# A change to a kernel

A Trainium2 kernel in raw Bass. Each change is traced through the code before it is run; then its result is given, and at the end why.

## The inputs

From the reference program:

~~~python
kernel_name = 'mk_seq_postln_d1_jaxref_r8_3568e0'
~~~

The reference program's inputs, by name, type and shape:

~~~text
L0_attn_x: float32 [2, 1024, 128]
L0_attn_Wq: float32 [128, 128]
L0_attn_bq: float32 [128]
L0_attn_Wk: float32 [128, 128]
L0_attn_bk: float32 [128]
L0_attn_Wv: float32 [128, 128]
L0_attn_bv: float32 [128]
L0_attn_Wo: float32 [128, 128]
L0_attn_bo: float32 [128]
L0_attn_Wpk: float32 [128, 128]
L0_attn_bpk: float32 [128]
L0_attn_Wpq: float32 [128, 128]
L0_attn_bpq: float32 [128]
L0_attn_rel_emb: float32 [128, 128]
L0_ffn_W1: float32 [8, 128, 256]
L0_ffn_b1: float32 [8, 256]
L0_ffn_W3: float32 [8, 128, 256]
L0_ffn_b3: float32 [8, 256]
L0_ffn_W2: float32 [8, 256, 128]
L0_ffn_b2: float32 [8, 128]
L0_ffn_Wg: float32 [128, 8]
L0_ffn_bg: float32 [8]
L0_ffn_Wf: float32 [128, 128]
L0_ffn_bf: float32 [128]
~~~

## The kernel

This version passes the check below. Parts that the changes do not touch are left out, as marked.

~~~python
import concourse.bass as bass
from concourse import mybir
from contextlib import ExitStack
F32 = mybir.dt.float32
BF16 = mybir.dt.bfloat16
F32R = mybir.dt.float32r
ALU = mybir.AluOpType
ACT = mybir.ActivationFunctionType
AX_X = mybir.AxisListType.X
B, T, D = 2, 1024, 128
H, DK = 16, 8
P = 128
NT = T // P
UNITS = B * H
S = 128
HALF = S // 2
ROWS = 48
NEAR = 3 * P
QH = 512
SCALE = 1.0 / 24.0 ** 0.5
LOW = -3.0e38
NE, HID = 8, 256
EPS = 1e-5
B_L, A_L, B_R, A_R, BASE_ROWS, M_ROW, T_ROWS = 48, 51, 54, 57, 60, 64, 66
Q_ORDER, K_ORDER = (0, 0, 0, 1, 1, 2), (0, 1, 2, 0, 1, 0)
SLOTS_BEFORE, SLOTS_AFTER = 2, 2
WARM_UP = 80
def head_mask(nc, pool, mask, sem, done):
    nc.gpsimd.memset(mask[:], 1.0).then_inc(sem, 1)
    pool.wait_ge(sem, done + 1)
    nc.gpsimd.affine_select(out=mask[:], in_=mask[:], compare_op=ALU.is_ge, fill=0.0, base=0,
                            pattern=[[-DK, H]], channel_multiplier=1).then_inc(sem, 1)
    pool.wait_ge(sem, done + 2)
    nc.gpsimd.affine_select(out=mask[:], in_=mask[:], compare_op=ALU.is_ge, fill=0.0, base=DK - 1,
                            pattern=[[DK, H]], channel_multiplier=-1).then_inc(sem, 1)
    pool.wait_ge(sem, done + 3)
def load_parts(sp, scratch, u, order, dst, done):
    if order is Q_ORDER:
        for r0, reps, part in ((0, 3, 0), (24, 2, 1), (40, 1, 2)):
            sp.dma_start(dst[r0:r0 + 8 * reps], bass.AP(scratch, (u * 3 + part) * DK * T,
                                                        [[0, reps], [T, DK], [1, T]])).then_inc(done, 16)
    else:
        for r0, parts in ((0, 3), (24, 2), (40, 1)):
            sides = [[0, 2]] if len(dst.shape) == 3 else []
            sp.dma_start(dst[r0:r0 + 8 * parts], bass.AP(scratch, u * 3 * DK * T,
                                                         [[T, parts * DK]] + sides + [[1, T]])).then_inc(done, 16)
def prologue(nc, a, scr, keep):
    ctx = ExitStack()
    with ctx:
        def sb(name, shape, dt=F32):
            return ctx.enter_context(nc.sbuf_tensor(name, shape, dt))
        def sem(name):
            return ctx.enter_context(nc.semaphore(name))
        x_sb = keep["xb"]
        w_sb = sb("w_sb", [P, 6, D])
        rel_sb = sb("rel_sb", [P, D])
        bias = sb("bias", [P, 4])
        bv_row = sb("bv_row", [P, D])
        xT = sb("xT", [P, B * T])
        wT = sb("wT", [P, 5, D])
        relT = sb("relT", [P, 2, S])
        turn = sb("turn", [P, S])
        qk = sb("qk", [P, 2, B * T])
        rest = sb("rest", [P, 3, T])
        room = keep["probs"][:].rearrange("p n q -> p (n q)").bitcast(BF16)
        parts = [room[:, w * 3 * B * T:(w + 1) * 3 * B * T].rearrange("p (k t) -> p k t", k=3) for w in range(2)]
        pos = sb("pos", [P, 2, S])
        posrel = sb("posrel", [P, 2 * S])
        posrest = sb("posrest", [P, 2 * S])
        posparts = sb("posparts", [P, 3, 2 * S], BF16)
        ends = sb("ends", [P, 2, 2 * H])
        far = sb("far", [P, T])
        farparts = room[:, 6 * B * T:6 * B * T + 3 * T].rearrange("p (k t) -> p k t", k=3)
        zrow = room[0:6, 6 * B * T + 3 * T:6 * B * T + 4 * T]
        zeros = sb("zeros", [P, S])
        hmask = sb("hmask", [P, H])
        ps = [ctx.enter_context(nc.psum_tensor(f"pp{i}", [P, QH], F32)) for i in range(8)]
        x_in, w_in, b_in, brow_in = sem("x_in"), sem("w_in"), sem("b_in"), sem("brow_in")
        masks, turned = sem("masks"), sem("turned")
        ident_ready, zero_ready = sem("ident_ready"), sem("zero_ready")
        pe_bank, copied = sem("pe_bank"), sem("copied")
        first_part, rest_done, second_part = sem("first_part"), sem("rest_done"), sem("second_part")
        split, pos_split = sem("split"), sem("pos_split")
        ends_set = sem("ends_set")
        tab_out, tab_in, rows_set = sem("tab_out"), sem("tab_in"), sem("rows_set")
        dve = sem("dve")
        v_done = sem("v_done")
        stored = sem("stored")
        block = ctx.enter_context(nc.Block())
        CHUNKS = [(0, 0), (1, 0), (0, 1), (2, 0), (1, 1)]
        W_T, QK0, POS, QK1, FAR_AT, V_AT, STEPS = 4, 6, 10, 11, 15, 17, 21
        def table_rows(queue, which, order, done):
            for r, part in enumerate(order):
                src = bass.AP(scr["tab"], part * P * 2 * S + which * S, [[2 * S, DK], [DK * 2 * S, H], [1, S]])
                queue.dma_start(keep["tab"][8 * r:8 * r + 8, which, :, :], src).then_inc(done, 16)
        @block.sync
        def _(sp):
            xv = a["L0_attn_x"].rearrange("b (t p) d -> p (b t) d", p=P)
            for g in range(4):
                sp.dma_start(x_sb[:, 4 * g:4 * g + 4, :], xv[:, 4 * g:4 * g + 4, :]).then_inc(x_in, 16)
            for i, n in enumerate(["Wq", "Wk", "Wv", "Wpk", "Wpq", "Wo"]):
                sp.dma_start(w_sb[:, i, :], a["L0_attn_" + n]).then_inc(w_in, 16)
            sp.dma_start(rel_sb[:], a["L0_attn_rel_emb"]).then_inc(w_in, 16)
            for i, n in enumerate(["bq", "bk", "bpk", "bpq"]):
                sp.dma_start(bias[:, i:i + 1], a["L0_attn_" + n].unsqueeze(1)).then_inc(b_in, 16)
            sp.wait_ge(zero_ready, 1)
            sp.dma_start(bass.AP(scr["ring"], S, [[2 * S, P], [P * 2 * S, 4 * NT], [1, S]]),
                         zeros[:].unsqueeze(1).to_broadcast([P, 4 * NT, S])).then_inc(stored, 16)
            def store_chunk(c):
                which, b = CHUNKS[c]
                sp.wait_ge(split, c + 1)
                if which == 2:
                    sp.dma_start(scr["far"][:], farparts).then_inc(keep["far_stored"], 16)
                    return
                for part in range(3):
                    dst = bass.AP(scr[("qparts", "kparts")[which]], (b * H * 3 + part) * DK * T,
                                  [[3 * DK * T, H], [T, DK], [1, T]])
                    sp.dma_start(dst, parts[which][:, part, b * T:(b + 1) * T])\
                        .then_inc(keep["parts_stored"][b], 16)
            store_chunk(0)
            sp.wait_ge(pos_split, 1)
            for part in range(3):
                sp.dma_start(scr["tab"][part], posparts[:, part, :]).then_inc(tab_out, 16)
            store_chunk(1)
            sp.wait_ge(tab_out, 48)
            table_rows(sp, 0, K_ORDER, stored)
            sp.wait_ge(keep["parts_stored"][0], 16 * 6)
            load_parts(sp, scr["qparts"], 0, Q_ORDER, keep["rawq"][0], keep["raw_in"][0])
            load_parts(sp, scr["kparts"], 0, K_ORDER, keep["rawk"][0], keep["raw_in"][0])
            store_chunk(2)
            store_chunk(3)
            store_chunk(4)
            sp.wait_ge(rows_set, 3)
            for dst in (keep["kst"][B_R:B_R + 6, :, 0, :], keep["kst"][B_L:B_L + 6, :, 1, :],
                        keep["qst"][BASE_ROWS:M_ROW, :, :]):
                rows = dst.shape[0]
                sp.dma_start(dst, zrow[0:rows, :].unsqueeze(1).to_broadcast([rows, 4, T])).then_inc(keep["rows_in"], 16)
            sp.wait_ge(stored, 16 * (1 + 6))
        @block.gpsimd
        def _(pool):
            nc.gpsimd.memset(turn[:], 0.0).then_inc(turned, 1)
            pool.wait_ge(turned, 1)
            nc.gpsimd.affine_select(out=turn[:], in_=turn[:], compare_op=ALU.not_equal, fill=1.0,
                                    base=-S, pattern=[[1, S]], channel_multiplier=1).then_inc(turned, 1)
            pool.wait_ge(turned, 2)
            nc.gpsimd.affine_select(out=turn[:], in_=turn[:], compare_op=ALU.not_equal, fill=1.0,
                                    base=0, pattern=[[1, S]], channel_multiplier=1).then_inc(turned, 1)
            nc.gpsimd.memset(keep["ident"][:], 0.0).then_inc(masks, 1)
            pool.wait_ge(masks, 1)
            nc.gpsimd.affine_select(out=keep["ident"][:], in_=keep["ident"][:], compare_op=ALU.not_equal, fill=1.0,
                                    base=0, pattern=[[-1, P]], channel_multiplier=1).then_inc(ident_ready, 1)
            nc.gpsimd.memset(zeros[:], 0.0).then_inc(zero_ready, 1)
            pool.dma_start(bv_row[:], a["L0_attn_bv"].partition_broadcast(P)).then_inc(brow_in, 16)
            pool.dma_start(keep["bo_row"][:], a["L0_attn_bo"].partition_broadcast(P)).then_inc(brow_in, 16)
            head_mask(nc, pool, hmask, masks, 1)
            nc.gpsimd.memset(keep["identb"][:], 0.0).then_inc(masks, 1)
            pool.wait_ge(masks, 5)
            nc.gpsimd.affine_select(out=keep["identb"][:], in_=keep["identb"][:], compare_op=ALU.not_equal, fill=1.0,
                                    base=0, pattern=[[-1, P]], channel_multiplier=1).then_inc(masks, 1)
            nc.gpsimd.memset(keep["cmask"][:], 1.0).then_inc(masks, 1)
            pool.wait_ge(masks, 7)
            nc.gpsimd.affine_select(out=keep["cmask"][:], in_=keep["cmask"][:], compare_op=ALU.is_ge, fill=0.0,
                                    base=-S, pattern=[[1, S]], channel_multiplier=1).then_inc(masks, 1)
            nc.gpsimd.memset(keep["pmask"][:], 1.0).then_inc(masks, 1)
            pool.wait_ge(masks, 9)
            for half, bound in ((0, HALF), (1, HALF + S)):
                m = keep["pmask"][half * HALF:(half + 1) * HALF, :]
                nc.gpsimd.affine_select(out=m, in_=m, compare_op=ALU.is_ge, fill=0.0,
                                        base=bound - 1 - half * HALF, pattern=[[-1, S]],
                                        channel_multiplier=-1).then_inc(masks, 1)
                pool.wait_ge(masks, 10 + half)
            nc.gpsimd.memset(zrow, 0.0).then_inc(rows_set, 1)
            nc.gpsimd.memset(keep["kst"][:], 1.0).then_inc(rows_set, 1)
            nc.gpsimd.memset(keep["qst"][:], 1.0).then_inc(rows_set, 1)
            pool.wait_ge(tab_out, 48)
            table_rows(pool, 1, Q_ORDER, tab_in)
            pool.wait_ge(tab_in, 16 * 6)
        @block.tensor
        def _(pe):
            pe.wait_ge(ident_ready, 1)
            step = 0
            def bank():
                if step >= 8:
                    pe.wait_ge(copied, step - 7)
                return ps[step % 8]
            for g in range(4):
                pe.wait_ge(x_in, 64)
                o = bank()
                for i in range(4):
                    last = nc.tensor.transpose(o[:, i * P:(i + 1) * P], x_sb[:, 4 * g + i, :], keep["ident"][:])
                last.then_inc(pe_bank, 1)
                step += 1
            pe.wait_ge(w_in, 7 * 16)
            pe.wait_ge(turned, 3)
            for g in range(2):
                o = bank()
                for i in range(4):
                    src = rel_sb[:] if g == 1 and i >= 2 else w_sb[:, 4 * g + i, :]
                    perm = turn[:] if g == 1 and i == 3 else keep["ident"][:]
                    last = nc.tensor.transpose(o[:, i * P:(i + 1) * P], src, perm)
                last.then_inc(pe_bank, 1)
                step += 1
            def project(bb):
                nonlocal step
                for which in range(2):
                    for g in (2 * bb, 2 * bb + 1):
                        o = bank()
                        nc.tensor.matmul(o[:], wT[:, which, :], xT[:, g * QH:(g + 1) * QH], start=True, stop=True)\
                            .then_inc(pe_bank, 1)
                        step += 1
            pe.wait_ge(copied, QK0)
            project(0)
            o = bank()
            nc.tensor.matmul(o[:, 0:S], wT[:, 3, :], relT[:, 0, :], start=True, stop=True)
            nc.tensor.matmul(o[:, S:2 * S], wT[:, 4, :], relT[:, 1, :], start=True, stop=True).then_inc(pe_bank, 1)
            step += 1
            project(1)
            pe.wait_ge(ends_set, 1)
            pe.wait_ge(copied, FAR_AT)
            for g in range(2):
                o = bank()
                for bb in range(B):
                    for which in range(2):
                        r0 = 4 * H * bb + 2 * H * which
                        last = nc.tensor.matmul(o[r0:r0 + 2 * H, :], ends[:, which, :],
                                                qk[:, which, bb * T + g * QH:bb * T + (g + 1) * QH],
                                                start=True, stop=True)
                last.then_inc(pe_bank, 1)
                step += 1
            for g in range(4):
                o = bank()
                for i in range(4):
                    last = nc.tensor.matmul(o[:, i * P:(i + 1) * P], xT[:, (4 * g + i) * P:(4 * g + i + 1) * P],
                                            wT[:, 2, :], start=True, stop=True)
                last.then_inc(pe_bank, 1)
                step += 1
            assert step == STEPS
        def chunk_src(which, b):
            return far[:] if which == 2 else qk[:, which, b * T:(b + 1) * T]
        def chunk_part(which, b, part):
            return (farparts if which == 2 else parts[which])[:, part, b * T:(b + 1) * T]
        @block.scalar
        def _(act):
            copies = [0]
            def evacuate(step):
                act.wait_ge(pe_bank, step + 1)
                o = ps[step % 8]
                if step < 4:
                    nc.scalar.activation(xT[:, step * QH:(step + 1) * QH], o[:], ACT.Copy).then_inc(copied, 1)
                elif step == 4:
                    nc.scalar.activation(wT[:, 0:4, :].rearrange("p a b -> p (a b)"), o[:], ACT.Copy).then_inc(copied, 1)
                elif step == 5:
                    nc.scalar.activation(wT[:, 4, :], o[:, 0:P], ACT.Copy)
                    nc.scalar.activation(keep["woT"][:], o[:, P:2 * P], ACT.Copy)
                    nc.scalar.activation(relT[:].rearrange("p a s -> p (a s)"), o[:, 2 * P:4 * P], ACT.Copy)\
                        .then_inc(copied, 1)
                elif step == POS:
                    nc.scalar.activation(pos[:, 0, :], o[:, 0:S], ACT.Identity, bias=bias[:, 2:3])
                    nc.scalar.activation(pos[:, 1, :], o[:, S:2 * S], ACT.Identity, bias=bias[:, 3:4]).then_inc(copied, 1)
                elif step < FAR_AT:
                    bb, i = (0, step - QK0) if step < POS else (1, step - QK1)
                    which, g = i // 2, 2 * bb + i % 2
                    nc.scalar.activation(qk[:, which, g * QH:(g + 1) * QH], o[:], ACT.Identity,
                                         bias=bias[:, which:which + 1]).then_inc(copied, 1)
                else:
                    g = step - FAR_AT
                    nc.scalar.activation(far[:, g * QH:(g + 1) * QH], o[:], ACT.Copy).then_inc(copied, 1)
                copies[0] += 1
            def first(c):
                act.wait_ge(copied, copies[0])
                nc.scalar.activation(chunk_part(*CHUNKS[c], 0), chunk_src(*CHUNKS[c]), ACT.Copy).then_inc(first_part, 1)
            def second(c):
                act.wait_ge(rest_done, c + 1)
                nc.scalar.activation(chunk_part(*CHUNKS[c], 1), rest[:, c % 3, :], ACT.Copy).then_inc(second_part, 1)
            for step in range(QK0):
                evacuate(step)
            act.wait_ge(b_in, 64)
            evacuate(6)
            evacuate(7)
            first(0)
            evacuate(8)
            evacuate(9)
            first(1)
            evacuate(POS)
            second(0)
            evacuate(11)
            evacuate(12)
            first(2)
            second(1)
            evacuate(13)
            evacuate(14)
            second(2)
            evacuate(15)
            evacuate(16)
            first(3)
            first(4)
            second(3)
            second(4)
        @block.vector
        def _(v):
            count = [0]
            def step(ins):
                count[0] += 1
                ins.then_inc(dve, 1)
                v.wait_ge(dve, count[0])
            def rest_parts(src, rem, out, done):
                step(nc.vector.tensor_tensor(rem, src, out[0], ALU.subtract))
                step(nc.vector.tensor_copy(out[1], rem))
                nc.vector.tensor_tensor(out[2], rem, out[1], ALU.subtract).then_inc(done, 1)
            def rest_of(c):
                v.wait_ge(first_part, c + 1)
                if c >= 3:
                    v.wait_ge(split, c - 2)
                nc.vector.tensor_tensor(rest[:, c % 3, :], chunk_src(*CHUNKS[c]), chunk_part(*CHUNKS[c], 0),
                                        ALU.subtract).then_inc(rest_done, 1)
            def third(c):
                v.wait_ge(rest_done, c + 1)
                v.wait_ge(second_part, c + 1)
                nc.vector.tensor_tensor(chunk_part(*CHUNKS[c], 2), rest[:, c % 3, :], chunk_part(*CHUNKS[c], 1),
                                        ALU.subtract).then_inc(split, 1)
# ... lines 321 to 347 left out
def attention(nc, a, scr, keep):
    ctx = ExitStack()
    with ctx:
        def sb(name, shape, dt=F32):
            return ctx.enter_context(nc.sbuf_tensor(name, shape, dt))
        def sem(name):
            return ctx.enter_context(nc.semaphore(name))
        ident, identb = keep["ident"], keep["identb"]
        tab = keep["tab"]
        qst, kst = ([keep[n][:, i] for i in range(4)] for n in ("qst", "kst"))
        rawq, rawk = keep["rawq"], keep["rawk"]
        vst = [sb(f"vst{i}", [P, NT, 32]) for i in range(2)]
# ... lines 360 to 372 left out
        nat = [ctx.enter_context(nc.psum_tensor(f"nat{i}", [P, T], F32)) for i in range(2)]
        tps = [ctx.enter_context(nc.psum_tensor(f"tps{i}", [P, QH], F32)) for i in range(2)]
        pv = ctx.enter_context(nc.psum_tensor("pv", [P, QH], F32))
        misc = ctx.enter_context(nc.psum_tensor("misc", [P, QH], F32))
# ... lines 377 to 392 left out
        LOADS = 3 + 3 + 2 + 2
        RAW_LOADS = 6
        def near_cols(t):
            return max(0, (t - 1) * P), min(T, (t + 2) * P)
        def far_pieces(t):
            lo, hi = near_cols(t)
            return [(i + 1, c0, c1) for i, (c0, c1) in enumerate(((0, lo), (hi, T))) if c1 > c0]
        FAR = [sum(len(far_pieces(t)) for t in range(n)) for n in range(NT + 1)]
        def slots():
            return range(-SLOTS_BEFORE, UNITS + SLOTS_AFTER)
        def unit(u):
            return 0 <= u < UNITS
        def rel_count(u, kind):
            return 2 * (u - 1) + kind + 1
        def t_tiles(s, t):
            u, i = (s - 1, t - 3) if t >= 3 else (s - 2, t + 5)
            return (u, (2 * i, 2 * i + 1)) if unit(u) else (u, ())
        PV_AT = {5: (1, 0), 7: (1, 1), 1: (2, 2), 3: (2, 3)}
        FIN_AT = 4
        MT_AT = 1
        RAW_AT = {2: 0, 3: 1, 5: 2, 6: 3}
        EARLY = SLOTS_BEFORE
        SUB_AT = {0: (0, 1), 1: (2, 3), 2: (4, 5), 3: (6, 7)}
        block = ctx.enter_context(nc.Block())
        @block.sync
        def _(sp):
            sp.wait_ge(keep["parts_stored"][0], 16 * 6)
            for s in slots():
                u = s + 2
                if u == H:
                    sp.wait_ge(keep["parts_stored"][1], 16 * 6)
                if unit(u) and u > 0:
                    i = u % 2
                    if u >= 2:
                        sp.wait_ge(raw_done, 4 * (u - 1))
                    load_parts(sp, scr["qparts"], u, Q_ORDER, rawq[i], raw_in[i])
                    load_parts(sp, scr["kparts"], u, K_ORDER, rawk[i], raw_in[i])
                u = s + 1
                if u == 0:
                    sp.wait_ge(keep["far_stored"], 16)
                if unit(u):
                    i = u % 4
                    if u >= 4:
                        sp.wait_ge(t_done, 16 * (u - 3))
                    done = unit_in[i]
                    load_parts(sp, scr["qparts"], u, Q_ORDER, qst[i], done)
                    load_parts(sp, scr["kparts"], u, K_ORDER, kst[i], done)
                    for kind, dst in enumerate((qst[i][A_L:A_L + 3], qst[i][A_R:A_R + 3], kst[i][B_L:B_L + 3, 0],
                                                kst[i][B_R:B_R + 3, 1])):
                        row = ((u // H) * 4 + kind) * H + u % H
                        sp.dma_start(dst, bass.AP(scr["far"], row * 3 * T, [[T, 3], [1, T]])).then_inc(done, 16)
                u = s + 1
                if unit(u):
                    i = u % 2
                    ring = i * 2 * NT * P * 2 * S
                    if u >= 2:
                        sp.wait_ge(skew_in[i], 32 * (u // 2))
                    for kind in range(2):
                        if u == 0:
                            sp.wait_ge(rel_early, kind + 1)
                        else:
                            sp.wait_ge(rel_done, rel_count(u, kind))
                        dst = bass.AP(scr["ring"], ring + kind * NT * P * 2 * S, [[2 * S, P], [P * 2 * S, NT], [1, S]])
                        sp.dma_start(dst, raw[i][:, kind, :, :]).then_inc(skew_out[kind], 16)
                    if u >= 2:
                        sp.wait_ge(near_done, NT * (u - 1))
                        sp.wait_ge(nat_done, NT * (u - 1))
                    for kind in range(2):
                        sp.wait_ge(skew_out[kind], 16 * (u + 1))
                        src = bass.AP(scr["ring"], ring + kind * NT * P * 2 * S,
                                      [[2 * S - 1, P], [P * 2 * S, NT], [1, 2 * S]])
                        sp.dma_start(skew[i][:, kind, :, HALF:HALF + 2 * S], src).then_inc(skew_in[i], 16)
        @block.gpsimd
        def _(pool):
            for i in range(2):
                for c in (0, NEAR - HALF):
                    nc.gpsimd.memset(skew[i][:, :, :, c:c + HALF].rearrange("p a t c -> p (a t) c"), 0.0)\
                        .then_inc(zeroed, 1)
            for i in range(2):
                nc.gpsimd.memset(vst[i][:], 0.0).then_inc(v_zero, 1)
            pool.wait_ge(v_zero, 2)
            for i in range(2):
                nc.gpsimd.memset(vst[i][:, :, DK:DK + 1], 1.0).then_inc(v_ones, 1)
            def set_v(u):
                if u >= 2:
                    pool.wait_ge(pv_done, 4 * (u - 1))
                else:
                    pool.wait_ge(v_ones, 2)
                b, h = u // H, u % H
                nc.gpsimd.tensor_copy(vst[u % 2][:, :, 0:DK], keep["v"][:, b * NT:(b + 1) * NT, h * DK:(h + 1) * DK])\
                    .then_inc(v_set, 1)
            for s in slots():
                u = s + 2
                if not unit(u):
                    if unit(s):
                        set_v(s)
                    if s == UNITS:
                        nc.gpsimd.tensor_tensor(keep["xb"][:], keep["xb"][:],
                                                keep["bo_row"][:].unsqueeze(1).to_broadcast([P, B * NT, D]),
                                                ALU.add).then_inc(xb_done, 1)
                    continue
                r = raw[u % 2]
                for kind in range(2):
                    if kind == 1 and unit(s):
                        set_v(s)
                    if u == 0:
                        continue
                    pool.wait_ge(raw_copied, 4 * u + 2 * kind + 2)
                    if rel_count(u, kind) >= 2:
                        pool.wait_ge(rel_done, rel_count(u, kind) - 1)
                    mask, col = ((keep["cmask"], S - 1), (keep["pmask"], 0))[kind]
                    for t in range(NT):
                        last = nc.gpsimd.tensor_scalar(fix[:, t, :], mask[:], r[:, kind, t, col:col + 1], 0.0,
                                                       ALU.mult, ALU.add)
                    last.then_inc(fix_done, 1)
                    pool.wait_ge(fix_done, rel_count(u, kind))
                    nc.gpsimd.tensor_tensor(r[:, kind], r[:, kind], fix[:], ALU.subtract).then_inc(rel_done, 1)
        @block.tensor
        def _(pe):
            def natural(u, t):
                n = NT * u + t
                if n == 0:
                    pe.wait_ge(zeroed, 4)
                    pe.wait_ge(keep["rows_in"], 16 * 3)
                if t == 0:
                    pe.wait_ge(unit_in[u % 4], 16 * LOADS * (u // 4 + 1))
                    if u == 0:
                        for _ in range(WARM_UP):
                            nc.tensor.matmul(nat[0][:, 0:2 * S], identb[:], keep["cmask"][:].bitcast(BF16),
                                             start=True, stop=True)
                    pe.wait_ge(skew_in[u % 2], 32 * (u // 2 + 1))
                if n >= 2:
                    pe.wait_ge(near_done, n - 1)
                    pe.wait_ge(far_done, FAR[NT] * ((n - 2) // NT) + FAR[(n - 2) % NT + 1])
                o, q, k = nat[t % 2], qst[u % 4], kst[u % 4]
                pk = skew[u % 2][:, 1]
                edge = min(t * P + HALF, T)
                started = set()
                for side, c0, c1 in ((0, 0, edge), (1, edge, T)):
                    for b0 in (0, QH):
                        l, r = max(c0, b0), min(c1, b0 + QH)
                        if r > l:
                            nc.tensor.matmul(o[:, l:r], q[0:BASE_ROWS, t * P:(t + 1) * P], k[0:BASE_ROWS, side, l:r],
                                             start=b0 not in started, stop=False, skip_group_check=True)
                            started.add(b0)
                for kt, p1, x0 in ((t - 1, P, 2 * P), (t, P, P), (t + 1, HALF, 0)):
                    if 0 <= kt < NT:
                        c = kt * P
                        last = nc.tensor.matmul(o[:, c:c + p1], pk[0:p1, kt, x0:x0 + P], ident[0:p1, 0:p1],
                                                start=False, stop=True, is_transpose=True, skip_group_check=True)
                last.then_inc(nat_done, 1)
            def transposed(u, n):
                kt, half = n // 2, n % 2
                g = 16 * u + n
                if g >= 2:
                    pe.wait_ge(exp_done, g - 1)
                elif g == 0:
                    pe.wait_ge(raw_copied, 4 * EARLY)
                pe.wait_ge(sub_done, NT * u + min(NT, kt + 2))
                o, q, k = tps[n % 2], qst[u % 4], kst[u % 4]
                G = near[u % 2]
                h0, h1 = half * QH, (half + 1) * QH
                first, last = True, None
                n0, n1 = max(h0, (kt - 1) * P), min(h1, kt * P + P + HALF)
                for side, c0, c1 in ((1, h0, min(h1, (kt - 1) * P)), (0, max(h0, kt * P + P + HALF), h1)):
                    if c1 > c0:
                        last = nc.tensor.matmul(o[:, c0 - h0:c1 - h0], k[0:T_ROWS, side, kt * P:(kt + 1) * P],
                                                q[0:T_ROWS, c0:c1], start=first, stop=False, skip_group_check=True)
                        first = False
                if n1 > n0:
                    for qt, p1, x0 in ((kt - 1, P, 2 * P), (kt, P, P), (kt + 1, HALF, 0)):
                        c = qt * P
                        if h0 <= c < h1 and 0 <= qt < NT:
                            last = nc.tensor.matmul(o[:, c - h0:c - h0 + p1], G[0:p1, qt, x0:x0 + P],
                                                    ident[0:p1, 0:p1], start=first, stop=True,
                                                    is_transpose=True, skip_group_check=True)
                            first = False
                last.then_inc(t_done, 1)
            for s in slots():
                for t in range(NT):
                    if unit(s):
                        natural(s, t)
                    if t == MT_AT and unit(s - 1):
                        u = s - 1
                        pe.wait_ge(m_done, u + 1)
                        if unit(s + 1):
                            pe.wait_ge(raw_copied, 4 * (s + 2))
                        elif unit(s - 3):
                            pe.wait_ge(fin_done, s - 2)
                        nc.tensor.transpose(misc_b[0:2 * NT, 0:P], mparts[:].rearrange("p a t -> p (a t)"), identb[:])\
                            .then_inc(mT_done, 1)
                    u, tiles = t_tiles(s, t)
                    if tiles and tiles[0] == 0:
                        pe.wait_ge(m_rows, 16 * (u + 1))
                    for n in tiles:
                        transposed(u, n)
                    if t in PV_AT:
                        lag, g = PV_AT[t]
                        u = s - lag
                        if unit(u):
                            pe.wait_ge(exp_done, 16 * u + 4 * g + 4)
                            if g == 0:
                                pe.wait_ge(v_set, u + 1)
                            if g == 0 and u >= 1:
                                pe.wait_ge(pv_copied, u)
                            for j in range(4):
                                last = nc.tensor.matmul(pv[32 * j:32 * j + 32, :], vst[u % 2][:, 2 * g + j // 2, :],
                                                        probs[:, 4 * g + j, :], start=g == 0, stop=g == 3)
                            last.then_inc(pv_done, 1)
                    if t == FIN_AT and unit(s - 2):
                        u = s - 2
                        pe.wait_ge(pv_copied, u + 1)
                        if unit(s + 2):
                            pe.wait_ge(raw_copied, 4 * (s + 2) + 2)
                        elif unit(s - 1):
                            pe.wait_ge(m_copied, s)
                        else:
                            pe.wait_ge(fin_done, u)
                        for i in range(4):
                            last = nc.tensor.transpose(misc[:, i * P:(i + 1) * P], pvs[u % 2][:, i * P:(i + 1) * P], ident[:])
                        last.then_inc(finT_done, 1)
                    if t in RAW_AT and unit(s + 2):
                        u, r = s + 2, RAW_AT[t]
                        kind, half = r // 2, r % 2
                        if r == 0:
                            pe.wait_ge(raw_in[u % 2], 16 * RAW_LOADS * (u // 2 + 1))
                        bank = (misc, tps[0], tps[1], pv)[r] if u < EARLY else misc
                        if u < EARLY:
                            if u >= 1:
                                pe.wait_ge(raw_copied, 4 * (u - 1) + r + 1)
                        elif r == 0 and unit(s - 1):
                            pe.wait_ge(m_copied, s)
                        elif r == 2 and unit(s - 2):
                            pe.wait_ge(fin_done, s - 1)
                        else:
                            pe.wait_ge(raw_copied, 4 * u + r)
                        for i in range(4):
                            tt = 4 * half + i
                            lhs = (rawq, rawk)[kind][u % 2][:, tt * P:(tt + 1) * P]
                            last = nc.tensor.matmul(bank[:, i * P:(i + 1) * P], lhs, tab[:, kind, u % H, :],
                                                    start=True, stop=True)
                        last.then_inc(raw_done, 1)
        @block.scalar
        def _(act):
            for s in slots():
                for t in range(NT):
                    u, tiles = t_tiles(s, t)
                    for n in tiles:
                        g = 16 * u + n
                        act.wait_ge(t_done, g + 1)
                        if g == 0:
                            for b in range(B):
                                act.wait_ge(keep["parts_stored"][b], 16 * 6)
                            act.wait_ge(keep["far_stored"], 16)
                            act.wait_ge(keep["rows_in"], 16 * 3)
                        if u >= 1:
                            act.wait_ge(pv_done, 4 * (u - 1) + n // 4 + 1)
                        nc.scalar.activation(probs[:, n, :], tps[n % 2][:], ACT.Exp, scale=SCALE).then_inc(exp_done, 1)
                    if t == MT_AT and unit(s - 1):
                        u = s - 1
                        act.wait_ge(mT_done, u + 1)
                        if u >= 1:
                            act.wait_ge(m_rows, 16 * u)
                        nc.scalar.activation(mrow[:], misc_b[0:2 * NT, 0:P], ACT.Copy).then_inc(m_copied, 1)
                        act.wait_ge(m_copied, u + 1)
                        act.dma_start(qst[u % 4][M_ROW:T_ROWS, :].rearrange("r (t c) -> r t c", c=P), mrow[:])\
                            .then_inc(m_rows, 16)
                    if t == 3 and unit(s - 2):
                        u = s - 2
                        act.wait_ge(pv_done, 4 * u + 4)
                        if u >= 2:
                            act.wait_ge(finT_done, u - 1)
                        nc.scalar.activation(pvs[u % 2][:], pv[:], ACT.Copy).then_inc(pv_copied, 1)
# ... lines 666 to 690 left out
            def m_wait(ins):
                steps[0] += 1
                ins.then_inc(m_step, 1)
                v.wait_ge(m_step, steps[0])
            def finish(u):
                v.wait_ge(finT_done, u + 1)
                nc.vector.tensor_reduce(csum[:].rearrange("p (h t) n -> p h t n", h=2),
                                        misc[:].rearrange("p (t r h n) -> p h t n r", t=4, r=2, h=2)[:, :, :, 0:DK + 1, :],
                                        AX_X, ALU.add).then_inc(fin_step, 1)
                v.wait_ge(fin_step, 2 * u + 1)
                nc.vector.reciprocal(crec[:], csum[:, :, DK]).then_inc(fin_step, 1)
                v.wait_ge(fin_step, 2 * u + 2)
                b, h = u // H, u % H
                nc.vector.tensor_tensor(keep["ctx"][:, b * NT:(b + 1) * NT, h * DK:(h + 1) * DK],
                                        csum[:, :, 0:DK], crec[:].unsqueeze(2).to_broadcast([P, NT, DK]),
                                        ALU.mult).then_inc(fin_done, 1)
# ... lines 707 to 749 left out
def ffn(nc, a, keep, out):
    ctx = ExitStack()
    NTOK = B * NT
    GROUPS = NTOK // 4
    GATE = 5
    FIRST_DOWN = GATE + 8
    HS = FIRST_DOWN + 2
    with ctx:
        def sb(name, shape, dt=F32):
            return ctx.enter_context(nc.sbuf_tensor(name, shape, dt))
        def sem(name):
            return ctx.enter_context(nc.semaphore(name))
# ... lines 762 to 797 left out
        ps = [ctx.enter_context(nc.psum_tensor(f"pf{i}", [P, QH], F32)) for i in range(8)]
        UP = 5
        DOWN, SIDE = (5, 6), 7
# ... lines 801 to 812 left out
        PER_GROUP = 2 * NE
        LAST = len(units) - 1
# ... lines 815 to 819 left out
        ENTRY = {(g, e): k for k, (g, e, _) in enumerate(entries)}
        NEXT_X1 = {0: 1, 2: 2, 3: 3}
        MIXT_AT, FINAL_AT, OUT_AT = PER_GROUP + 7, PER_GROUP + 9, PER_GROUP + 10
        ROOTS_AT = LAST - 4
# ... lines 824 to 849 left out
        def _(pool):
# ... lines 851 to 856 left out
            def low(c):
                pool.wait_ge(w_hi_done, 2 * c + 2)
                for lo, hi, w in ((w3_lo, w3_hi, w3), (w1_lo, w1_hi, w1)):
                    nc.gpsimd.tensor_tensor(lo[:, 2 * c:2 * c + 2], w[:, 2 * c:2 * c + 2], hi[:, 2 * c:2 * c + 2],
                                            ALU.subtract).then_inc(w_lo_done, 1)
# ... lines 862 to 879 left out
            for g in range(GROUPS - 1):
                pool.wait_ge(rr2, g + 1)
                for i in range(4 * g, 4 * g + 4):
                    nc.gpsimd.tensor_scalar(y[:, i, :], y[:, i, :], mv[:, i, 0:1], rstd[:, i:i + 1],
                                            ALU.subtract, ALU.mult).then_inc(od_first, 1)
        @block.tensor
        def _(pe):
            def transposes(g, src, bank, done):
                for i in range(4):
                    last = nc.tensor.transpose(ps[bank][:, i * P:(i + 1) * P], src[:, 4 * g + i, :], ident[:])
                last.then_inc(done, 1)
            def project(g):
                pe.wait_ge(ctxT_c, g + 1)
                for i in range(4):
                    last = nc.tensor.matmul(ps[4 + g][:, i * P:(i + 1) * P], xT[:, 4 * g + i, :], keep["woT"][:],
                                            start=True, stop=True)
                last.then_inc(proj, 1)
            def down_entry(k):
# ... lines 898 to 901 left out
                if e == NE:
                    last = nc.tensor.matmul(o[:], gwT[:], b2diag[:, 4 * g:4 * g + 4, :], start=True, stop=True)
                else:
                    m = PER_GROUP * g + 2 * e
                    pe.wait_ge(hsd, m + 2)
                    for i in range(4):
                        for c in range(2):
                            last = nc.tensor.matmul(o[:, i * P:(i + 1) * P], hs[(m + c) % HS][:, i * P:(i + 1) * P],
                                                    w2[:, e, c, :], start=c == 0, stop=c == 1)
                last.then_inc(down, 1)
            def mixed_back(g, bank):
                pe.wait_ge(mixed, 4 * (ENTRY[g, NE - 1] + 1))
                transposes(g, acc, bank, mixT)
            def final(g, bank):
                pe.wait_ge(mixT_c, g + 1)
                for i in range(4):
                    last = nc.tensor.matmul(ps[bank][:, i * P:(i + 1) * P], xT[:, 4 * g + i, :], wf[:],
                                            start=True, stop=True)
                last.then_inc(fin, 1)
# ... lines 921 to 932 left out
            for n, (g, e, c) in enumerate(units):
# ... lines 934 to 940 left out
                for j, w_h, w_l in ((2 * n, w3_hi, w3_lo), (2 * n + 1, w1_hi, w1_lo)):
# ... lines 942 to 946 left out
                    o, cols = ps[j % UP], slice(c * P, (c + 1) * P)
                    nc.tensor.matmul(o[:], w_h[:, e, cols], x_h, start=True, stop=False)
                    nc.tensor.matmul(o[:], w_l[:, e, cols], x_h, start=False, stop=False)
                    if n == 0:
                        pe.wait_ge(x_lo_first, 1)
                    nc.tensor.matmul(o[:], w_h[:, e, cols], x_l, start=False, stop=True).then_inc(up, 1)
                if n in NEXT_X1:
                    m = NEXT_X1[n]
# ... lines 955 to 960 left out
                if n == GATE - 1:
                    pe.wait_ge(w_gate, 32)
                    pe.wait_ge(x1T_c, GROUPS)
                    for i in range(NTOK):
                        last = nc.tensor.matmul(ps[SIDE][:, i * NE:(i + 1) * NE], xT[:, i, :], wg[:], start=True, stop=True)
                    last.then_inc(lg, 1)
                    pe.wait_ge(w2_in, 16)
                if n == FIRST_DOWN:
                    pe.wait_ge(gwd, 1)
                    nc.tensor.transpose(ps[SIDE][:, 0:P], gw[:].rearrange("p t e -> p (t e)"), ident[:]).then_inc(gwTd, 1)
                if n == entries[ENTRY[0, NE]][2]:
                    pe.wait_ge(gwTc, 1)
# ... lines 973 to 990 left out
            def copy_group(g, bank, done):
                nc.scalar.activation(xT[:, 4 * g:4 * g + 4, :].rearrange("p t d -> p (t d)"), ps[bank][:], ACT.Copy)\
                    .then_inc(done, 1)
            def copy_x1(g, bank):
                act.wait_ge(x1T, g + 1)
                nc.scalar.activation(x_hi[:, 4 * g:4 * g + 4, :].rearrange("p t d -> p (t d)"), ps[bank][:], ACT.Copy)
                copy_group(g, bank, x1T_c)
            def high(c):
                if c == 0:
                    act.wait_ge(w_first, 32)
                elif c == 1:
                    act.wait_ge(w_rest, 32)
                for hi, w in ((w3_hi, w3), (w1_hi, w1)):
                    nc.scalar.activation(hi[:, 2 * c:2 * c + 2], w[:, 2 * c:2 * c + 2], ACT.Copy).then_inc(w_hi_done, 1)
            def root(g, ready, done):
                act.wait_ge(ready, g + 1)
                nc.scalar.activation(rstd[:, 4 * g:4 * g + 4], mv[:, 4 * g:4 * g + 4, 1], ACT.Sqrt, bias=epsc[:])\
                    .then_inc(done, 1)
            def silu(m):
                act.wait_ge(hgd, m + 1)
                if m >= HS:
                    g, e, _ = units[m - HS]
                    act.wait_ge(down, ENTRY[g, e] + 1)
                nc.scalar.activation(hs[m % HS][:], hg[m % 2][:], ACT.Silu).then_inc(hsd, 1)
# ... lines 1015 to 1061 left out
            def step(ins):
                count[0] += 1
                ins.then_inc(dv, 1)
                v.wait_ge(dv, count[0])
            def norm_stats(g, done):
                for i in range(4 * g, 4 * g + 4):
                    last = nc.vector.bn_stats(stats[:, i, :], y[:, i, :])
                step(last)
                for i in range(4 * g, 4 * g + 4):
                    last = nc.vector.bn_aggr(mv[:, i, :], stats[:, i, :])
                last.then_inc(done, 1)
            def one_over(g, roots, done):
                v.wait_ge(roots, g + 1)
                nc.vector.reciprocal(rstd[:, 4 * g:4 * g + 4], rstd[:, 4 * g:4 * g + 4]).then_inc(done, 1)
            def residual(g):
                v.wait_ge(proj, g + 1)
                nc.vector.tensor_tensor(y[:, 4 * g:4 * g + 4, :].rearrange("p t d -> p (t d)"), ps[4 + g][:],
                                        keep["xb"][:, 4 * g:4 * g + 4, :].rearrange("p t d -> p (t d)"),
                                        ALU.add).then_inc(yadd, 1)
                v.wait_ge(yadd, g + 1)
                norm_stats(g, rs)
# ... lines 1083 to 1101 left out
            def output_stats(g, bank):
                v.wait_ge(fin, g + 1)
                if g == 0:
                    v.wait_ge(x1_bf, 1)
                nc.vector.tensor_tensor(y[:, 4 * g:4 * g + 4, :].rearrange("p t d -> p (t d)"), ps[bank][:],
                                        x1[:, 4 * g:4 * g + 4, :].rearrange("p t d -> p (t d)"), ALU.add).then_inc(fy, 1)
                v.wait_ge(fy, g + 1)
                norm_stats(g, rs2)
            def first_norm(g):
                v.wait_ge(rr, g + 1)
                for i in range(4 * g, 4 * g + 4):
                    nc.vector.tensor_scalar(x1[:, i, :], y[:, i, :], mv[:, i, 0:1], rstd[:, i:i + 1],
                                            ALU.subtract, ALU.mult).then_inc(x1_done, 1)
# ... lines 1115 to 1182 left out
NAMES = ["L0_attn_x", "L0_attn_Wq", "L0_attn_bq", "L0_attn_Wk", "L0_attn_bk", "L0_attn_Wv", "L0_attn_bv",
# ... lines 1184 to 1186 left out
def build(nc, a, out):
    scr = {
        "qparts": nc.dram_tensor("qparts", [UNITS, 3, DK, T], BF16, kind="Internal"),
        "kparts": nc.dram_tensor("kparts", [UNITS, 3, DK, T], BF16, kind="Internal"),
        "far": nc.dram_tensor("far_rows", [P, 3, T], BF16, kind="Internal"),
        "tab": nc.dram_tensor("pos_parts", [3, P, 2 * S], BF16, kind="Internal"),
        "ring": nc.dram_tensor("skew_ring", [2, 2, NT * P, 2 * S], F32, kind="Internal"),
    }
    ctx = ExitStack()
    with ctx:
        keep = {}
        for name, shape, dt in (("ident", [P, P], F32), ("identb", [P, P], BF16), ("cmask", [P, S], F32),
# ... lines 1199 to 1202 left out
            keep[name] = ctx.enter_context(nc.sbuf_tensor(name, shape, dt))
        keep["probs"] = ctx.enter_context(nc.sbuf_tensor("probs", [P, 16, QH], F32))
        stacks = ExitStack()
        with stacks:
            keep["tab"] = stacks.enter_context(nc.sbuf_tensor("tab", [ROWS, 2, H, S], BF16))
            keep["qst"] = stacks.enter_context(nc.sbuf_tensor("qst", [T_ROWS, 4, T], BF16))
            keep["kst"] = stacks.enter_context(nc.sbuf_tensor("kst", [T_ROWS, 4, 2, T], BF16))
            for name in ("rawq", "rawk"):
                keep[name] = [stacks.enter_context(nc.sbuf_tensor(f"{name}{i}", [ROWS, T], BF16)) for i in range(2)]
            keep["parts_stored"] = [stacks.enter_context(nc.semaphore(f"parts_stored{b}")) for b in range(B)]
            keep["far_stored"] = stacks.enter_context(nc.semaphore("far_stored"))
            keep["rows_in"] = stacks.enter_context(nc.semaphore("rows_in"))
            keep["raw_in"] = [stacks.enter_context(nc.semaphore(f"raw_in{i}")) for i in range(2)]
# ... lines 1216 to 1218 left out
def kernel(**inputs):
# ... lines 1220 to 1224 left out
    for name in NAMES:
        x = np.ascontiguousarray(inputs[name])
        arrays[f"in_{name}"] = x
        args[name] = nc.dram_tensor(f"in_{name}", x.shape, mybir.dt.from_np(x.dtype), kind="ExternalInput").ap()
    out = nc.dram_tensor("out_0_dram", (B, T, D), F32, kind="ExternalOutput").ap()
# ... lines 1230 to 1232 left out
~~~

## The check

Each version is built for the chip and then run in the instruction-level simulator with its race detector on. The run must end, and the outputs must be finite and agree with the reference within bounds. A version can fail by a data race, a semaphore race, a deadlock, NaN or inf, wrong values, a read of memory that it has not written, or a refusal by the build. The simulator fills memory that was never written with NaN and refuses most reads of bytes that still belong to an earlier tile.

## Change 1, to the kernel above

~~~diff
--- before.py
+++ after.py
@@ -21,7 +21,8 @@
 LOW = -3.0e38
 NE, HID = 8, 256
 EPS = 1e-5
-B_L, A_L, B_R, A_R, BASE_ROWS, M_ROW, T_ROWS = 48, 51, 54, 57, 60, 64, 66
+B_L, A_L, B_R, A_R, BASE_ROWS, M_ROW, T_ROWS = 48, 51, 54, 57, 60, 126, 128
+ONES_ROWS = 64
 Q_ORDER, K_ORDER = (0, 0, 0, 1, 1, 2), (0, 1, 2, 0, 1, 0)
 SLOTS_BEFORE, SLOTS_AFTER = 2, 2
 WARM_UP = 80
@@ -130,9 +131,9 @@
             store_chunk(2)
             store_chunk(3)
             store_chunk(4)
-            sp.wait_ge(rows_set, 3)
+            sp.wait_ge(rows_set, 4)
             for dst in (keep["kst"][B_R:B_R + 6, :, 0, :], keep["kst"][B_L:B_L + 6, :, 1, :],
-                        keep["qst"][BASE_ROWS:M_ROW, :, :]):
+                        keep["qst"][BASE_ROWS:ONES_ROWS, :, :]):
                 rows = dst.shape[0]
                 sp.dma_start(dst, zrow[0:rows, :].unsqueeze(1).to_broadcast([rows, 4, T])).then_inc(keep["rows_in"], 16)
             sp.wait_ge(stored, 16 * (1 + 6))
@@ -171,7 +172,10 @@
                 pool.wait_ge(masks, 10 + half)
             nc.gpsimd.memset(zrow, 0.0).then_inc(rows_set, 1)
             nc.gpsimd.memset(keep["kst"][:], 1.0).then_inc(rows_set, 1)
-            nc.gpsimd.memset(keep["qst"][:], 1.0).then_inc(rows_set, 1)
+            pool.wait_ge(rows_set, 2)
+            nc.gpsimd.memset(keep["qst"][0:ONES_ROWS], 1.0).then_inc(rows_set, 1)
+            pool.wait_ge(rows_set, 3)
+            nc.gpsimd.memset(keep["qst"][ONES_ROWS:T_ROWS], 0.0).then_inc(rows_set, 1)
             pool.wait_ge(tab_out, 48)
             table_rows(pool, 1, Q_ORDER, tab_in)
             pool.wait_ge(tab_in, 16 * 6)
@@ -532,7 +536,7 @@
                     for b0 in (0, QH):
                         l, r = max(c0, b0), min(c1, b0 + QH)
                         if r > l:
-                            nc.tensor.matmul(o[:, l:r], q[0:BASE_ROWS, t * P:(t + 1) * P], k[0:BASE_ROWS, side, l:r],
+                            nc.tensor.matmul(o[:, l:r], q[0:M_ROW, t * P:(t + 1) * P], k[0:M_ROW, side, l:r],
                                              start=b0 not in started, stop=False, skip_group_check=True)
                             started.add(b0)
                 for kt, p1, x0 in ((t - 1, P, 2 * P), (t, P, P), (t + 1, HALF, 0)):
~~~

### Trace

1. The hunks in order.
 - Constants: `M_ROW` goes 64 to 126, `T_ROWS` 66 to 128, and `ONES_ROWS = 64` is new. `qst` becomes [128, 4, 1024] BF16 and `kst` [128, 4, 2, 1024] BF16.
 - SP prologue: the wait on `rows_set` goes 3 to 4, and the zero-row DMA target becomes `qst[60:64]`.
 - Pool prologue: the single `qst` memset becomes two, 1.0 on rows 0:64 and 0.0 on rows 64:128, with waits on `rows_set` at 2 and 3.
 - `natural`: the matmul's contraction goes from rows 0:60 to 0:126 of `qst` and `kst`, writing the same `nat` banks.
 - Unchanged text with changed meaning: `k[0:T_ROWS...]` and `q[0:T_ROWS...]` in `transposed`, and the ACT DMA into `qst[u % 4][M_ROW:T_ROWS, :]`.

2. Space. A row of `qst` is 4·1024·2 = 8192 bytes and a row of `kst` is 16384 bytes. Only the partition count grows, and an SBUF tensor reserves its bytes on all 128 partitions whatever its first dimension. The per-partition total is therefore the same, and no other tensor sits under partitions 66 to 127 of that range. Dimension 0 is exactly 128, the maximum.

3. `rows_set` counts. The printed increments are all on Pool: `zrow` memset 1, `kst` memset 2, `qst[0:64]` 3, `qst[64:128]` 4. `pool.wait_ge(rows_set, 2)` needs the two earlier memsets, both already issued. `pool.wait_ge(rows_set, 3)` needs the third, also issued. Neither can block for ever. The third memset starts only once the first two are complete, and the fourth only once the third is, so each threshold has one meaning. SP waits for 4, the full sum. Could SP starve Pool? Pool's following wait, `tab_out` at 48, is fed by SP's table stores, which precede SP's `rows_set` wait, so no cycle arises.

4. Legality of the memsets. Both write SBUF with partitions taken from dimension 0, starting at 0 and at 64, 64 partitions each, a quadrant boundary in both cases. The two ranges are disjoint and together cover all of `qst`, and `kst[:]` covers all 128 rows. Every byte of the enlarged tensors is therefore written.

5. Zero-row DMAs. The third target has `rows = 4`, and the source is `zrow[0:4, :]` of a six-row `zrow`. Before the change it was 60:64 as well, because `M_ROW` was 64, so the DMA is identical. Three DMAs give `rows_in` = 48, which matches `16 * 3`. The DMAs overwrite bytes that Pool memset, and the wait at 4 orders them. The memset of rows 64:128 is not touched by them.

6. Does `natural` now multiply anything nonzero in rows 60 to 125? `qst` rows 60:64 are zero by DMA. `qst` rows 64:126 are zero by memset. `kst` rows 60:126 are 1.0 on both sides by memset. The unit loads write `qst`/`kst` rows 0:48, `A_L:A_L+3` = 51:54, `A_R:A_R+3` = 57:60, `B_L:B_L+3` = 48:51 and `B_R:B_R+3` = 54:57. None reaches row 60. Each extra term is 0·1 = 0, finite, so the sum is that of rows 0:60.

7. Is the widened read ordered with the writes? For n = 0, PE waits `keep["rows_in"]` at 48. Those DMAs were issued only after `rows_set` reached 4, so both `qst` memsets and the `kst` memset are complete. Later n come after on the same queue. Slots 1 to 3 are covered too: the memsets and zero DMAs span all four slots, and each slot's load is still gated by `unit_in[u % 4]`. For u = 4, slot 0 is reloaded after `t_done` ≥ 16, and rows 60:126 are not rewritten.

8. `M_ROW` DMA against `natural`. Take u = 0. ACT writes rows 126:128 of slot 0 in slot s = 1 while PE may run `natural(1, t)` on slot 1. Even within slot 0, `q[0:M_ROW]` stops at row 125. The write starts at row 126, so there is no shared byte. For u = 4, the m rows overwrite those of unit 0. That DMA follows `m_copied`, which follows `mT_done`, then `m_done` of unit 4, and in turn unit 4's `natural` tiles. Those waited on `unit_in[0]`, loads SP issued after `t_done` ≥ 16, the end of unit 0's transposed reads. The link through `m_done` lies partly in left-out lines, and the change does not alter it.

9. Does the memset of 0.0 race with the first m-row write? The same chain leads back through PE's `rows_in` wait to `rows_set` = 4, so the zeroes land before the ACT DMA. The destination is 2 rows viewed as [2, 8, 128], with its later dimensions inside one row. The row count `T_ROWS - M_ROW` is still 2, matching the 16×128 of `mrow`.

10. `transposed` with K = 128. Rows 0:60 are data, 60:126 contribute 1·0, and 126:128 contribute 1·m for both m parts. Formerly rows 64:66 held those m parts against ones in `kst`. The product is the same. The wait `m_rows` at `16 * (u + 1)` still precedes the first tile. For u = 0 it is 16, met after one ACT DMA. The last unit, u = 31, waits for 512, which 32 DMAs give.

11. PE operand rules. K = 126 and 128 both start at partition 0, stay within 128 rows, and leave the output columns of each bank the same. `start=b0 not in started` is untouched, so the bits are cleared on each bank's first matmul as before. Could a row-tile conflict appear in a bank? All operands start at partition 0, and the half-height transposes with `p1` = 64 do too, so none sits in a separate row tile from the wide matmuls. A wider contraction adds no new start position.

12. Unprinted lines: other uses of `T_ROWS` or `M_ROW` there are not visible, and nothing is rested on them.

13. Weighing. The riskiest new access is `q[0:M_ROW, ...]` with `k[0:M_ROW, ...]` in `natural`. It would be wrong if rows 60 to 125 held anything but zeros against finite values. It is closed by `nc.gpsimd.memset(keep["qst"][ONES_ROWS:T_ROWS], 0.0)`, `sp.wait_ge(rows_set, 4)` and PE's wait on `rows_in`. The forecast is a pass.

Verdict before the run: it passes the check (chance of passing: 94 in 100).

### Result

The version passed the check. It also gave the right result on a Trainium2 chip.

## Why change 1 passed

A near version failed with a data race:

~~~text
RaceCondition: Serialization hazard (Pool instruction with Q7 core 4 writing SBUF partitions 64-79 then Pool instruction with Q7 core 0 writing SBUF partitions 64-79): the earlier instruction is Pool instruction #25 and engine Pool is only synchronized with Pool instructions through #23 when the current instruction issues; two Q7 cores both reading, or both writing, the same 16 SBUF partitions at the same time can corrupt data and hang the Pool engine (seen on trn2 hardware). Make the Pool engine wait for the earlier instruction's completion before it issues the current one.
Earlier instruction:
[cut]
~~~

From that version to this one:

~~~diff
--- before.py
+++ after.py
@@ -173,5 +173,7 @@
             nc.gpsimd.memset(zrow, 0.0).then_inc(rows_set, 1)
             nc.gpsimd.memset(keep["kst"][:], 1.0).then_inc(rows_set, 1)
+            pool.wait_ge(rows_set, 2)
             nc.gpsimd.memset(keep["qst"][0:ONES_ROWS], 1.0).then_inc(rows_set, 1)
+            pool.wait_ge(rows_set, 3)
             nc.gpsimd.memset(keep["qst"][ONES_ROWS:T_ROWS], 0.0).then_inc(rows_set, 1)
             pool.wait_ge(tab_out, 48)
~~~

The easiest place to break is the split of the `qst` memset. Pool's Q7 cores are counted from the operand's start partition. `keep["kst"][:]` starts at 0 and now has 128 rows, so core 4 writes partitions 64-79. `keep["qst"][ONES_ROWS:T_ROWS]` starts at 64, so there core 0 writes the same partitions. The bytes differ, but the message gives the deciding rule: two cores both writing the same 16 partitions at once can corrupt data and hang Pool. The Trainium skill's GPSIMD page adds that consecutive Pool instructions are no barrier between cores.

The near version lacked both added waits. Its message names core 4, then core 0, on partitions 64-79. The earlier instruction #25 is likely the `kst` memset: `zrow` covers rows 0:6 and `qst[0:ONES_ROWS]` stops at 63, so neither gives core 4 work there. The later one is likely the memset of `qst[ONES_ROWS:T_ROWS]`.

`pool.wait_ge(rows_set, 2)` makes Pool wait for `kst` to finish, which closes that pair. `pool.wait_ge(rows_set, 3)` also orders the two `qst` memsets, which share no partitions. Keeping only one of the two waits was not run. Before the change, `kst[:]` and `qst[:]` both started at 0, so each core kept its own partitions. The values hold as well: rows 64 to 125 of `qst` are zero against finite ones in `kst`.

The trace in hindsight. The forecast was right. Step 3 decided it: it read the waits at 2 and 3 and found that the third memset starts only after the first two complete and the fourth only after the third, which is the protection the near version lacked. It tested them only for blocking and for the meaning of each threshold. Step 4 noted the starts 0 and 64 and the disjoint bytes, but never asked which Q7 core serves partitions 64-79, so the real hazard was closed without being named. Step 13 ranked the wider matmul read as riskiest; the near version's run points to the Pool writes instead. Step 8 leaned on left-out lines for `m_done`, and step 12 left other uses of `T_ROWS` and `M_ROW` open; the pass raises no fault there in the simulator, and the chip result was right.

To carry over. When a Pool memset is split so that one piece starts at a nonzero partition, map Q7 cores from each operand's own start and check for a wait that covers the completion of every earlier Pool instruction that writes the same 16 partitions with another core, even where the bytes are disjoint.
